# A change to a kernel

A Trainium2 kernel in raw Bass. Each change is traced through the code before it is run; then its result is given, and at the end why.

## The inputs

From the reference program:

~~~python
kernel_name = 'mk_conv_preact_d4_conv_nchw16_r2_c6fa05'
~~~

The reference program's inputs, by name, type and shape:

~~~text
x: float32 [8, 16, 112, 112]
L0_conv_w_qkv: float32 [48, 16]
L0_conv_w_proj: float32 [16, 16]
L0_conv_b_proj: float32 [16]
L0_conv_rel_pos_h: float32 [7, 1]
L0_conv_rel_pos_w: float32 [7, 1]
L1_conv_weight: float32 [16, 144]
L2_conv_W: float32 [4, 4, 48, 48, 3, 3]
L2_conv_b: float32 [4, 4, 48]
L3_conv_weight_int8: float32 [16, 16, 3, 3]
L3_conv_scale_weight: float32 [16]
L3_conv_bias: float32 [16]
~~~

## The kernel

This version passes the check below. Parts that the changes do not touch are left out, as marked.

~~~python
import numpy as np
import concourse.bass as bass
from concourse import mybir
from contextlib import ExitStack
FP32 = mybir.dt.float32
BF16 = mybir.dt.bfloat16
ALU = mybir.AluOpType
ACT = mybir.ActivationFunctionType
AX = mybir.AxisListType
B, CH, H, W = 8, 16, 112, 112
PW = 4
WPX = PW * PW
BLK = 8
BROWS = H // 4
XW = W // 2
BP = BLK * CH
WROWS = BROWS // PW
CHUNK = PW * XW
NWIN = XW // PW
SUBS = 2
SW = NWIN // SUBS
NSUB = WROWS * SUBS
G = H // 2
HG = G // 2
XP = W + 2
EPS = 1e-5
COLS, ROWS = 4, 4
RIGHT, UP, DOWN = 0, 1, 2
NQ = 4
QG = G // NQ
QX = W // NQ
QN = QG * QX
# ... lines 33 to 38 left out
def has_single(col, row):
    return col == 0 or 0 < row < ROWS - 1
# ... lines 41 to 47 stand in the diff
    if out == UP:
        return ("pair", row - 1, 1)
    return ("half", HALF_OF[col, row]) if (col, row) in HALF_OF else ("pair", 3, 1)
# ... lines 51 to 70 left out
def units_in(m):
    return units_of(body_of(m))
# ... lines 73 to 79 stand in the diff
    def wrote(m, what, key):
        n[key] = n.get(key, 0) + n_dmas(key)
# ... lines 82 to 86 left out
        for (cell, late) in body_of(m):
# ... lines 88 to 94 left out
def halo_values(m, what):
# ... lines 96 to 98 left out
    for (key, v), (_, v1) in zip(HALOS[0, what], HALOS[1, what]):
        for j in range(B - 2):
# ... lines 101 to 129 stand in the diff
    return sum(cell in shared_in(m) for cell, _, _ in units_in(m)[:end])
def vec_value(m, k):
    per = sum(cell in SHARED_MID for cell, _, _ in UNITS)
# ... lines 133 to 140 stand in the diff
        for _has, _at in ((has_pair, W_PAIR), (has_single, W_SINGLE)):
            if _has(*_c):
# ... lines 143 to 145 left out
def conv_block(nc, x, wqkv, wproj, bproj, rel_bias, w1, wc, bc, w3, sw3, b3, g_all, ident, out):
    ctx = ExitStack()
    with ctx:
        def sb(name, shape, dt=FP32):
            return ctx.enter_context(nc.sbuf_tensor(name, shape, dt))
        def sem(name):
            return ctx.enter_context(nc.semaphore(name))
# ... lines 153 to 155 left out
        P = [sb(f"pair{r}", [128, G, XP]) for r in range(ROWS)]
        S = [sb(f"half{k}", [128, HG, XP]) for k in range(3)]
        X2 = sb("stream2", [128, QG, W])
        X1 = sb("stream1", [128, QG, W])
        w_all = sb("w_cells", [128, W_ALL])
# ... lines 161 to 173 stand in the diff
        den = sb("softmax_sum", [BP, SW * WPX])
        att = sb("att", [BP, 3, CHUNK])
        st0 = sb("stats0", [BP, NQ, 6])
        st1 = sb("stats1", [BP, NQ, 6])
        st2 = sb("stats2", [128, NQ, 6])
        st3 = sb("stats3", [128, NQ, 6])
        mv0 = sb("meanvar0", [BP, 2])
        mv1 = sb("meanvar1", [BP, 2])
# ... lines 182 to 184 left out
        nm0 = sb("norm0", [BP, 4])
        nm1 = sb("norm1", [128, 4])
        nm2 = sb("norm2", [128, 4])
        nm3 = sb("norm3", [128, 4, B])
        dev1 = sb("deviation1", [BP, 1])
# ... lines 190 to 193 left out
        swF = sb("sw_last", [128, 2])
        conv_ps = ctx.enter_context(nc.psum_tensor("conv_banks", [128, 4, 512], FP32))
# ... lines 196 to 202 stand in the diff
            spare[0:BP, h * E_LEN:(h + 1) * E_LEN].rearrange("p (w a) -> p w a", w=SW) for h in range(2)]
        eye = spare[0:BP, 2 * E_LEN:2 * E_LEN + BP]
# ... lines 205 to 211 left out
        Q = [flat[3].bitcast(BF16)[:, t * G * XP:(t + 1) * G * XP].rearrange("p (g x) -> p g x", g=G)
             for t in range(2)]
        QH = [flat[4 + t].bitcast(BF16).rearrange("p (g x) -> p g x", g=G) for t in range(2)]
# ... lines 215 to 217 left out
        consts_in = sem("consts_in")
        zeroed = sem("zeroed")
# ... lines 220 to 226 stand in the diff
        vec_relu_done = sem("vec_relu_done")
        added = sem("added")
        finished = sem("finished")
        conv1_done = sem("conv1_done")
        added1 = sem("added1")
        moved = sem("moved")
        side_chain = sem("side_chain")
        conv1_chain = sem("conv1_chain")
        main_chain = sem("main_chain")
# ... lines 236 to 241 stand in the diff
        xn_ready = sem("xn_ready")
        qkv_done = sem("qkv_done")
# ... lines 244 to 247 left out
        first_chain = sem("first_chain")
# ... lines 249 to 252 left out
        proj_done = sem("proj_done")
        x1_ready = sem("x1_ready")
# ... lines 255 to 260 stand in the diff
        prm_in = sem("prm_in")
        amax_in = sem("amax_in")
# ... lines 263 to 270 left out
        q_halo = [[sem(f"q_halo{t}{h}") for h in range(2)] for t in range(2)]
        conv3_done = sem("conv3_done")
# ... lines 273 to 279 stand in the diff
        def unit_banks(k):
            return 2 * (k % 2)
        def unit_operands(k, cell, o, u, quarters):
            n = unit_banks(k)
            bias = 3 * CELLS.index(cell) + o
            key = out_place(*cell, o)
            far = has_single(*cell)
            for q in quarters:
# ... lines 288 to 295 left out
                if key[0] == "half":
                    dst = S[key[1]][64 * u:64 * u + 32, :, cols].rearrange("p (b g) j -> p b g j", b=2)
                else:
                    own = P[key[1]][32 * key[2]:32 * key[2] + 32, :, cols]
                    if far:
                        dst = own.rearrange("p (b g) j -> p b g j", b=2)[:, :, QG * u:QG * (u + 1), :]
# ... lines 302 to 350 stand in the diff
                    sp.wait_ge(conv_done, NS - 4)
                    sp.sem_inc(sp_held, 1)
                    sp.wait_ge(x3_stored, (B - 1) * 16)
                    load_last(0, 0, 4)
                    load_last(1, 4, B - 1)
# ... lines 356 to 358 left out
            def load_last(t, first, end):
                for i in range(first, end):
# ... lines 361 to 380 stand in the diff
                             (bp_sb[:], bproj), (w_c1[:], w1), (b_cell[:], bc),
# ... lines 382 to 396 stand in the diff
            sp.wait_ge(x3_stored, B * 16)
            load_last(1, B - 1, B)
# ... lines 399 to 431 left out
        def _(pool):
# ... lines 433 to 445 left out
            def rstd_of(i, k):
                rstd(i, k, (nm0, nm1, nm2)[k][:].rearrange("p (k n) -> p k n", n=1), 1)
            rstd_of(0, 0)
            n = 0
            for T in (P[0], P[2], P[3], *S, P[1]):
                rows = T.shape[1]
# ... lines 452 to 454 left out
                for at, g in (((32, 0), (96, rows - 1)) if rows == HG else
                              ((64, 0), (96, 0), (64, rows - 1), (96, rows - 1))):
# ... lines 457 to 468 stand in the diff
                for T in (Q[t], QH[t]):
                    n = clear(T[:, :, 0:XP:XP - 1], q_zeroed, n)
# ... lines 471 to 475 left out
        def _(act):
            def side_step(m, kind, k):
                i = m + 2
                if kind == "qkv":
                    act.wait_ge(qkv_done, i * WROWS + k + 1)
                    if isinstance(m, int) and m == -2:
                        act.wait_ge(first_weighted, SUBS * max(k - 1, 0))
                    else:
                        act.wait_ge(att_ready, i * NSUB + SUBS * max(k - 1, 0))
                    nc.scalar.activation(QKV[:, k % 2], side_ps[0:BP, :, 0:CHUNK], ACT.Copy
                                         ).then_inc(qkv_ready, 1)
                else:
                    act.wait_ge(scores_ready, i * NSUB + k + 1)
                    e = first_E[k % 4] if isinstance(m, int) and m == -2 else E[:, k % 2]
                    nc.scalar.activation(e, e, ACT.Exp).then_inc(exp_done, 1)
            def empty(m, k, cell, o, u):
                act.wait_ge(conv_done, unit_base(m) + k + (2 if cell == LAST and u == 0 else 1))
                if (cell, o, u) == ((0, 3), RIGHT, 0) and not (isinstance(m, int) and m < 0):
                    act.wait_ge(added, m + 1)
                if cell == LAST:
                    n = unit_banks(k)
                    bias = 3 * CELLS.index(cell) + o
                    dst = P[3][:, 1:1 + QG, 1 + 2 * QX * u:1 + 2 * QX * (u + 1)].rearrange("p g (b j) -> p b g j", j=QX)
                    src = conv_ps[:, n:n + 2, 0:QN].rearrange("p b (g j) -> p b g j", j=QX)
                    nc.scalar.activation(dst, src, ACT.Relu, bias=b_cell[:, bias:bias + 1]).then_inc(relu_done, 1)
                    return
                for dst, src, b_ap in unit_operands(k, cell, o, u, range(2 if cell in shared_in(m) else NQ)):
                    done = nc.scalar.activation(dst, src, ACT.Relu, bias=b_ap)
# ... lines 504 to 511 stand in the diff
            for j in range(NSUB):
                if j % SUBS == SUBS - 1 and j + 1 < NSUB:
                    side_step(-2, "qkv", (j + 1) // SUBS)
# ... lines 515 to 522 stand in the diff
            for t in range(2):
                act.wait_ge(xf_in[t], 4 * 16)
# ... lines 525 to 534 left out
        @block.tensor
        def _(pe):
# ... lines 537 to 547 stand in the diff
                    wait_halos(pe, i - 1, "conv1")
                    pe.wait_ge(qkv_ready, (i + 1) * WROWS + attending)
                else:
                    pe.wait_ge(added1, i * NQ + 1)
                pe.sem_inc(pe_held, 1)
                a, b = 2 * half, 2 * half + 1
                for xs in ((a, b), (b, a)):
                    for kx in range(3):
                        for s in range(NQ):
                            at = slice(64 * (s // 2), 64 * (s // 2) + 64)
                            xq = xs[s // 2]
                            rhs = S[INPUT[1]][at, QG * (s % 2):QG * (s % 2 + 1), QX * xq + kx:QX * (xq + 1) + kx]
                            done = nc.tensor.matmul(side_ps[32 * s:32 * s + 32, xq % 3, 0:QN],
                                                    w_c1[at, 32 * kx:32 * kx + 32], rhs, start=kx == 0, stop=kx == 2)
                done.then_inc(conv1_done, 1)
# ... lines 563 to 570 stand in the diff
                elif kind == "var1":
                    var_step(i, 1, mv1, ga[:], 128)
                elif kind == "mean2":
                    mean_step(m + 1, 2, mv2, ga[:], 128)
                elif kind == "var2":
                    var_step(m + 1, 2, mv2, ga[:], 128)
                elif kind == "conv1":
                    conv1(m + 1, 0 if isinstance(m, int) and m == B - 2 else 1, k)
                elif kind == "qkv":
                    pe.wait_ge(xn_ready, i * WROWS + k + 1)
                    pe.wait_ge(qkv_ready, i * WROWS + k)
                    if k and not (isinstance(m, int) and m == -2):
                        pe.wait_ge(added1, (m + 2) * NQ)
                    rhs = att[:, k % 3, :].rearrange("p (i w j) -> p w i j", i=PW, j=PW)
                    for o in range(3):
                        done = nc.tensor.matmul(side_ps[0:BP, o, 0:CHUNK], wq_sb[:, o, :], rhs, start=True, stop=True)
# ... lines 587 to 596 stand in the diff
                if first:
                    wait_halos(pe, m, cell, ("pair",))
                if not (isinstance(m, int) and m < 0 and k < 2):
                    pe.wait_ge(relu_done, unit_base(m) + k - 1)
# ... lines 601 to 623 left out
                if single and (first or not has_pair(*cell)):
                    pe.sem_inc(pe_held, 1)
                T = S[single_place(*cell)[1]] if single else None
                for kx in range(3) if single else []:
                    at = W_SINGLE[cell, o] + 32 * kx
                    for q in range(NQ):
                        for h in range(2):
                            rows = slice(64 * h, 64 * h + 64)
                            done = nc.tensor.matmul(conv_ps[32 * q:32 * q + 32, n + h, 0:QN], w_all[rows, at:at + 32],
                                                    T[rows, QG * u:QG * (u + 1), QX * q + kx:QX * (q + 1) + kx],
                                                    start=kx == 0 and not has_pair(*cell), stop=kx == 2)
                return done
# ... lines 636 to 643 stand in the diff
                    seen = cell
            pe.wait_ge(consts_in, N_CONST * 16)
            def first_sums(kind, j, done_sem):
                e = first_E[j % 4].rearrange("p w (a b) -> p (w a) b", b=WPX)
                for b in range(WPX):
                    done = nc.tensor.matmul(first_sum(kind, j), eye, e[:, :, b], start=b == 0, stop=b == WPX - 1)
                done.then_inc(done_sem, 1)
# ... lines 651 to 670 left out
                first_sums("num", j, first_num_done)
# ... lines 672 to 682 stand in the diff
            mean_step(0, 3, flat3, ga[:], 128, B)
# ... lines 684 to 687 left out
            for s in range(28):
                t, g = s // 14, 4 * (s % 14)
                if g % HG == 0:
                    pe.wait_ge(q_halo[t][g // HG], 8 * 16)
# ... lines 692 to 699 left out
        def _(dve):
            class Chain:
# ... lines 702 to 705 left out
                def inc(self, ins):
                    self.n += 1
                    return ins.then_inc(self.s, 1)
                def wait(self):
                    dve.wait_ge(self.s, self.i * self.per + self.n)
                def hold(self):
                    self.wait()
                    dve.sem_inc(held, 1)
                def end(self):
                    assert self.n == self.per, self.n
            side = Chain(side_chain, SIDE_CHAIN)
            second = Chain(conv1_chain, CONV1_CHAIN)
# ... lines 718 to 743 stand in the diff
                if k == 0:
                    dve.wait_ge(norm_sems[0]["norm_ready"], i + 1)
                    dve.sem_inc(held, 1)
# ... lines 747 to 761 stand in the diff
                    if cell not in cells:
                        continue
                    dve.wait_ge(conv_done, unit_base(m) + k + 1)
                    for dst, src, b_ap in unit_operands(k, cell, o, u, range(2, NQ)):
                        done = nc.vector.tensor_scalar(dst, src, b_ap, 0.0, ALU.add, ALU.max)
                    done.then_inc(vec_relu_done, 1)
            def products(i, j, ch, e):
                k, s = divmod(j, SUBS)
                if s == 0:
                    dve.wait_ge(qkv_ready, i * WROWS + k + 1)
# ... lines 772 to 787 left out
            def weigh(i, j):
# ... lines 789 to 797 left out
                side.wait()
                side.inc(nc.vector.tensor_tensor(e4, e4, v, ALU.mult))
                side.inc(nc.vector.reciprocal(den[:], den[:]))
                side.wait()
                side.inc(nc.vector.tensor_reduce(mx[:], ea, AX.X, ALU.add))
                side.wait()
# ... lines 804 to 814 stand in the diff
                    ch.inc(nc.vector.bn_stats(st[:, c, :], rows[:, c * QN:(c + 1) * QN]))
            def first_weigh(j):
                k, s = divmod(j, SUBS)
                lo, hi = s * SW * WPX, (s + 1) * SW * WPX
# ... lines 819 to 822 left out
            def first_divide(j):
                k, s = divmod(j, SUBS)
                lo, hi = s * SW * WPX, (s + 1) * SW * WPX
# ... lines 826 to 829 left out
                first.wait()
                nc.vector.tensor_tensor(att[:, k % 3, lo:hi], first_sum("num", j), den[:], ALU.mult).then_inc(att_ready, 1)
# ... lines 832 to 838 stand in the diff
                        if j == 0:
                            normalise_chunk(0, 0)
# ... lines 841 to 847 left out
                    if j >= 6 and j % SUBS == 0:
# ... lines 849 to 867 stand in the diff
                nc.vector.bn_aggr(mv2[:], st2[:].rearrange("p c k -> p (c k)")
                                  ).then_inc(norm_sems[2]["meanvar_ready"], 1)
                norm(i, 2, second, mv2, nm2[:, 3:4], nm2)
                normalise_stream(2, nm2, i)
                second.end()
            def finish(m, i):
                main_.start(i)
                dve.wait_ge(moved, i + 1)
                dve.sem_inc(held, 1)
                dve.wait_ge(relu_done, unit_base(m) + 1 + units_in(m).index((LAST, RIGHT, 1)))
                nc.vector.tensor_tensor(X2[:], P[3][:, 1:1 + QG, 1:W + 1], X2[:], ALU.add).then_inc(added, 1)
# ... lines 879 to 889 left out
            def move_stream(i):
                if not (isinstance(i, int) and i == 0):
                    dve.wait_ge(x3_stored, i * 16)
                nc.vector.tensor_copy(X2[:], X1[:]).then_inc(moved, 1)
            def body(m):
# ... lines 895 to 901 stand in the diff
                        empty(m, SHARED_LATE[-1:])
                        move_stream(m + 1)
                    else:
                        empty(m, SHARED_LAST)
                        finish(m, m)
# ... lines 907 to 944 stand in the diff
            last.start(0)
            f3 = all3[:].rearrange("p k b -> p (k b)")
            n3 = nm3[:].rearrange("p k b -> p (k b)")
            nc.vector.tensor_copy(nm3[:, 0, :], all3[:, 0, :]).then_inc(norm_sems[3]["meanvar_ready"], 1)
            norm(0, 3, last, f3[:, 0:2 * B], ext[:, 1, :], n3, B)
            dve.wait_ge(norm_sems[3]["norm_ready"], 1)
# ... lines 951 to 953 left out
            last.wait()
# ... lines 955 to 976 left out
            for t in range(2):
                for c in range(NQ):
                    v = VF[:, c * 14 * W:(c + 1) * 14 * W]
                    dve.wait_ge(v_ready, t * NQ + c + 1)
                    last.inc(nc.vector.tensor_scalar(v, v, 127.0, -127.0, ALU.min, ALU.max))
                    last.wait()
                    nc.vector.tensor_scalar(Q[t][:, 14 * c:14 * (c + 1), 1:W + 1], v.rearrange("p (g w) -> p g w", w=W),
                                            ROUND, ROUND, ALU.add, ALU.subtract).then_inc(q_ready, 1)
            for s in range(28):
                t, g = s // 14, 4 * (s % 14)
                xc = XF[t][:, g * W:(g + 4) * W]
# ... lines 988 to 994 stand in the diff
ROUND = 1.5 * 2.0 ** 23
SIDE_CHAIN = 2 * (NQ + 3) + NSUB * 7
# ... lines 997 to 1001 left out
        half, grp, s = (blk // 4, blk // 2 % 2, blk % 2) if kind == "pair" else (blk // 2 % 2, 0, blk % 2)
        ri = (-1, 2)[s] if half else s
        ch = 16 * chans[grp]
# ... lines 1005 to 1009 left out
def _arrays(a):
# ... lines 1011 to 1022 stand in the diff
    w1 = a["L1_conv_weight"].reshape(CH, CH, 3, 3)
    w1s = np.concatenate([_stationary(w1, 0, [0], kx, "single") for kx in range(3)], 1)
    wc = np.zeros((128, W_ALL), f)
    for kind, at in (("pair", W_PAIR), ("single", W_SINGLE)):
# ... lines 1027 to 1034 left out
        half, kx = q // 3, q % 3
# ... lines 1036 to 1065 left out
~~~

## The check

Each version is built for the chip and then run in the instruction-level simulator with its race detector on. The run must end, and the outputs must be finite and agree with the reference within bounds. A version can fail by a data race, a semaphore race, a deadlock, NaN or inf, wrong values, a read of memory that it has not written, or a refusal by the build. The simulator fills memory that was never written with NaN and refuses most reads of bytes that still belong to an earlier tile.

## Change 1, to the kernel above

~~~diff
--- before.py
+++ after.py
@@ -41,7 +41,7 @@
 CELLS = [(c, r) for c in range(COLS) for r in range(ROWS)]
 LAST = (COLS - 1, ROWS - 1)
 HALF_OF = {(0, 0): 1, (0, 1): 0, (0, 2): 1, (1, 0): 2, (1, 1): 0, (2, 0): 1, (2, 1): 0, (3, 0): 1, (3, 1): 0}
-INPUT = ("half", 2)
+INPUT = ("input", 2)
 def out_place(col, row, out):
     if out == RIGHT:
         return ("pair", row, 0)
@@ -73,7 +73,7 @@
 def unit_base(m):
     return 0 if isinstance(m, int) and m < 0 else m * NB + NF
 def n_dmas(key):
-    return 6 if key[0] == "half" else 2
+    return 2 if key[0] == "pair" else 6
 def count_halos():
     n = {}
     need = {}
@@ -101,29 +101,44 @@
             assert (key, v + j * (v1 - v)) in HALOS[j, what]
         got.append((key, m * (16 * (v1 - v)) + 16 * v))
     return got
-PE_FIRST = {0: [("mean0", 0), ("var0", 0), ("qkv", 0), ("conv1", 0), ("conv1", 1), ("mean2", 0), ("var2", 0), ("qkv", 1)],
-            6: [("proj", 0), ("qkv", 2)], 12: [("proj", 1), ("qkv", 3)], 19: [("proj", 2), ("qkv", 4)],
-            26: [("proj", 3), ("qkv", 5)], 31: [("proj", 4), ("qkv", 6)], 36: [("proj", 5)], 41: [("proj", 6)],
-            42: [("mean1", 0)], 43: [("var1", 0)]}
-PE_MID = {0: [("mean0", 0)], 1: [("var0", 0)], 2: [("qkv", 0)], 3: [("conv1", 0)], 6: [("conv1", 1)],
-          7: [("mean2", 0)], 8: [("var2", 0), ("qkv", 1)], 13: [("proj", 0), ("qkv", 2)],
-          18: [("proj", 1), ("qkv", 3)], 24: [("proj", 2), ("qkv", 4)], 34: [("proj", 3), ("qkv", 5)],
-          42: [("proj", 4), ("qkv", 6)], 47: [("proj", 5)], 51: [("proj", 6)], 52: [("mean1", 0)],
-          53: [("var1", 0)]}
-PE_LATE = {0: [("conv1", 0)], 1: [("conv1", 1)], 2: [("mean2", 0)], 3: [("var2", 0)]}
-ACT_FIRST = {0: [("qkv", 0), ("exp", 0), ("qkv", 1), ("exp", 1)], 4: [("exp", 2)], 5: [("qkv", 2)], 6: [("exp", 3)],
-             10: [("exp", 4)], 12: [("qkv", 3)], 13: [("exp", 5)], 17: [("exp", 6)], 19: [("qkv", 4)], 20: [("exp", 7)],
-             24: [("exp", 8)], 26: [("qkv", 5), ("exp", 9)], 29: [("exp", 10)], 31: [("qkv", 6), ("exp", 11)],
-             33: [("exp", 12)], 36: [("exp", 13)]}
-ACT_MID = {2: [("qkv", 0)], 3: [("exp", 0)], 8: [("qkv", 1), ("exp", 1)], 10: [("exp", 2)],
-          13: [("qkv", 2), ("exp", 3)], 16: [("exp", 4)], 18: [("qkv", 3)], 19: [("exp", 5)], 22: [("exp", 6)],
-          24: [("qkv", 4)], 25: [("exp", 7)], 32: [("exp", 8)], 34: [("qkv", 5)], 35: [("exp", 9)],
-          39: [("exp", 10)], 42: [("qkv", 6), ("exp", 11)], 45: [("exp", 12)], 47: [("exp", 13)]}
-SP_FIRST = {0: ["conv1", "input"], 42: ["x1"], 43: ["x"]}
-SP_MID = {3: ["conv1"], 11: ["input"], 34: ["x3"], 52: ["x1"], 53: ["x"]}
-SP_LATE = {0: ["conv1"], 3: ["input"], 34: ["x3"]}
+PE_FIRST = {0: [("qkv", 0, 0), ("conv1", 0, 0), ("conv1", 1, 0), ("mean2", 0, 0), ("var2", 0, 0), ("qkv", 1, 0)],
+            5: [("proj", 0, 0), ("qkv", 2, 0)], 12: [("proj", 1, 0), ("qkv", 3, 0)],
+            19: [("proj", 2, 0), ("qkv", 4, 0)], 26: [("proj", 3, 0), ("qkv", 5, 0)],
+            30: [("proj", 4, 0), ("qkv", 6, 0)], 35: [("proj", 5, 0)], 40: [("proj", 6, 0)],
+            41: [("mean1", 0, 0)], 42: [("var1", 0, 0), ("mean0", 0, 1)], 43: [("var0", 0, 1)],
+            45: [("qkv", 0, 1)], 46: [("conv1", 0, 1)], 47: [("conv1", 1, 1)], 48: [("mean2", 0, 1)],
+            49: [("var2", 0, 1)]}
+PE_MID = {0: [("qkv", 1, 0)], 4: [("proj", 0, 0), ("qkv", 2, 0)], 10: [("proj", 1, 0), ("qkv", 3, 0)],
+          27: [("proj", 2, 0), ("qkv", 4, 0)], 43: [("proj", 3, 0), ("qkv", 5, 0)],
+          48: [("proj", 4, 0), ("qkv", 6, 0)], 52: [("proj", 5, 0)], 57: [("proj", 6, 0)], 58: [("mean1", 0, 0)],
+          59: [("var1", 0, 0), ("mean0", 0, 1)], 60: [("var0", 0, 1)], 62: [("qkv", 0, 1)],
+          63: [("conv1", 0, 1)], 64: [("conv1", 1, 1)], 65: [("mean2", 0, 1)], 66: [("var2", 0, 1)]}
+PE_BEFORE = {0: [("qkv", 1, 0)], 4: [("proj", 0, 0), ("qkv", 2, 0)], 10: [("proj", 1, 0), ("qkv", 3, 0)],
+             27: [("proj", 2, 0), ("qkv", 4, 0)], 43: [("proj", 3, 0), ("qkv", 5, 0)],
+             48: [("proj", 4, 0), ("qkv", 6, 0)], 52: [("proj", 5, 0)], 57: [("proj", 6, 0)],
+             58: [("mean1", 0, 0)], 59: [("var1", 0, 0)], 63: [("conv1", 0, 1), ("conv1", 1, 1)],
+             64: [("mean2", 0, 1)], 65: [("var2", 0, 1)]}
+ACT_FIRST = {0: [("qkv", 0, 0), ("exp", 0, 0), ("qkv", 1, 0), ("exp", 1, 0)], 3: [("exp", 2, 0)],
+             5: [("qkv", 2, 0)], 6: [("exp", 3, 0)], 9: [("exp", 4, 0)], 11: [("qkv", 3, 0)],
+             12: [("exp", 5, 0)], 16: [("exp", 6, 0)], 19: [("qkv", 4, 0), ("exp", 7, 0)], 23: [("exp", 8, 0)],
+             26: [("qkv", 5, 0), ("exp", 9, 0)], 28: [("exp", 10, 0)], 30: [("qkv", 6, 0), ("exp", 11, 0)],
+             33: [("exp", 12, 0)], 35: [("exp", 13, 0)], 45: [("qkv", 0, 1)], 46: [("exp", 0, 1)]}
+ACT_MID = {0: [("qkv", 1, 0), ("exp", 1, 0)], 2: [("exp", 2, 0)], 4: [("qkv", 2, 0), ("exp", 3, 0)],
+           7: [("exp", 4, 0)], 10: [("qkv", 3, 0)], 11: [("exp", 5, 0)], 19: [("exp", 6, 0)],
+           26: [("qkv", 4, 0)], 27: [("exp", 7, 0)], 38: [("exp", 8, 0)], 43: [("qkv", 5, 0), ("exp", 9, 0)],
+           45: [("exp", 10, 0)], 48: [("qkv", 6, 0), ("exp", 11, 0)], 50: [("exp", 12, 0)], 53: [("exp", 13, 0)],
+           62: [("qkv", 0, 1)], 63: [("exp", 0, 1)]}
+ACT_BEFORE = {0: [("qkv", 1, 0), ("exp", 1, 0)], 2: [("exp", 2, 0)], 4: [("qkv", 2, 0), ("exp", 3, 0)],
+              7: [("exp", 4, 0)], 10: [("qkv", 3, 0)], 11: [("exp", 5, 0)], 19: [("exp", 6, 0)],
+              26: [("qkv", 4, 0)], 27: [("exp", 7, 0)], 38: [("exp", 8, 0)], 43: [("qkv", 5, 0), ("exp", 9, 0)],
+              45: [("exp", 10, 0)], 48: [("qkv", 6, 0), ("exp", 11, 0)], 50: [("exp", 12, 0)],
+              53: [("exp", 13, 0)]}
+SP_FIRST = {6: ["xb"], 40: ["xa"]}
+SP_MID = {4: ["xb"], 34: ["x3"], 52: ["xa"]}
+SP_BEFORE = {4: ["xb"], 34: ["x3"]}
+SP_LATE = {34: ["x3"]}
 SP_LAST = {NL - 4: ["last"]}
-SHARED_MID, SHARED_LATE, SHARED_LAST = [], [], []
+SHARED_MID, SHARED_LATE, SHARED_LAST = [(0, 0), (0, 1), (0, 2), (0, 3)], [(0, 0), (0, 1), (0, 2), (0, 3)], []
 def shared_in(m):
     return {-1: [], B - 2: SHARED_LATE, B - 1: SHARED_LAST}.get(m, SHARED_MID) if isinstance(m, int) else SHARED_MID
 def n_shared(m, end):
@@ -133,8 +148,8 @@
     if not isinstance(m, int):
         return m * per + n_shared(m, k + 1)
     return max(min(m, B - 2), 0) * per + (n_shared(B - 2, NB) if m == B - 1 else 0) + n_shared(m, k + 1)
-def sides(m, first, mid, late, last={}):
-    return {-1: first, B - 2: late, B - 1: last}.get(m, mid) if isinstance(m, int) else mid
+def sides(m, first, mid, before, late={}, last={}):
+    return {-1: first, B - 3: before, B - 2: late, B - 1: last}.get(m, mid) if isinstance(m, int) else mid
 W_PAIR, W_SINGLE, _n = {}, {}, 0
 for _c in CELLS:
     for _o in cell_outs(*_c):
@@ -161,13 +176,13 @@
         w_c1 = sb("w_conv1", [128, 3 * 32])
         b_cell = sb("b_cells", [128, 3 * len(CELLS)])
         wq_sb = sb("w_qkv_sb", [BP, 3, BP])
-        wp_sb = sb("w_proj_sb", [BP, BP])
+        wp_sb = sb("w_proj_sb", [BP, 2, 2, 128])
         bp_sb = sb("b_proj_sb", [BP, 1])
         relb = sb("rel_bias_sb", [BP, WPX * WPX])
         ga = sb("g_all_sb", [128, 128])
         minus_half = sb("minus_half", [128, B])
         XA = sb("x_block", [BP, BROWS * XW])
-        XB = sb("x1_block", [BP, BROWS * XW])
+        XB = sb("stream0", [128, QG, W])
         QKV = sb("qkv", [BP, 2, 3, CHUNK])
         E = sb("scores", [BP, 2, SW, WPX * WPX])
         mx = sb("score_max", [BP, SW * WPX])
@@ -196,7 +211,9 @@
         side_ps = ctx.enter_context(nc.psum_tensor("side_banks", [128, 3, 512], FP32))
         stat_ps = ctx.enter_context(nc.psum_tensor("stat_bank", [128, 512], FP32))
         relw = E[:, 0, 0, :]
-        STAT = stat_ps[:, 2 * CHUNK:512]
+        def stat(k):
+            return stat_ps[:, CHUNK + 16 * k:CHUNK + 16 * (k + 1)]
+        proj_ps = stat_ps[:, 0:CHUNK]
         E_LEN = SW * WPX * WPX
         spare = P[1][:].rearrange("p g x -> p (g x)")
         first_E = [E[:, 0], E[:, 1]] + [
@@ -220,7 +237,7 @@
         half_set = sem("half_set")
         relb_ready = sem("relb_ready")
         x_in = sem("x_in")
-        x1_in = sem("x1_in")
+        xb_in = sem("xb_in")
         w_in = sem("w_in")
         conv_done = sem("conv_done")
         relu_done = sem("relu_done")
@@ -236,6 +253,7 @@
         held = sem("held")
         sp_held = sem("sp_held")
         pe_held = sem("pe_held")
+        pool_held = sem("pool_held")
         norm_sems = [{n: sem(f"{n}{k}") for n in ("meanvar_ready", "mean_done", "spread_ready",
                                                   "var_done", "base_ready", "rstd_done", "norm_ready")}
                      for k in range(4)]
@@ -255,6 +273,7 @@
         c_ready = sem("c_ready")
         x3_stored = sem("x3_stored")
         halo = {("pair", r, g): sem(f"halo_{r}_{g}") for r in range(ROWS) for g in range(2)}
+        halo[INPUT] = sem("halo_input")
         halo |= {("half", k): sem(f"halo_half{k}") for k in range(3)}
         amax_ready = sem("amax_ready")
         prm_out = sem("prm_out")
@@ -273,7 +292,7 @@
         scaled = sem("scaled")
         summed = sem("summed")
         out_stored = sem("out_stored")
-        def wait_halos(eng, m, what, kinds=("pair", "half")):
+        def wait_halos(eng, m, what, kinds=("pair", "half", "input")):
             for key, value in halo_values(m, what):
                 if key[0] in kinds:
                     eng.wait_ge(halo[key], value)
@@ -302,49 +321,42 @@
                     else:
                         dst = own[:, HG * u:HG * (u + 1), :].rearrange("p (b g) j -> p b g j", b=2)
                 yield dst, conv_ps[at, n:n + 2, 0:QN].rearrange("p b (g j) -> p b g j", j=QX), b_ap
+        def send_half(eng, key):
+            T, s = S[key[1]], halo[key]
+            for at in (0, 64):
+                eng.dma_start(T[at + 32:at + 48, 1:HG], T[at + 16:at + 32, 0:HG - 1]).then_inc(s, 16)
+                eng.dma_start(T[at + 48:at + 64, 0:HG - 1], T[at:at + 16, 1:HG]).then_inc(s, 16)
+            eng.dma_start(T[96:112, 0], T[16:32, HG - 1]).then_inc(s, 16)
+            eng.dma_start(T[48:64, HG - 1], T[64:80, 0]).then_inc(s, 16)
         block = ctx.enter_context(nc.Block())
         @block.sync
         def _(sp):
             def load_x(i):
                 if not (isinstance(i, int) and i == 0):
-                    sp.wait_ge(x1_ready, i * WROWS)
+                    sp.wait_ge(xn_ready, i * WROWS)
                 for h in range(2):
                     for g in range(NQ):
                         at = 64 * h + 16 * g
                         sp.dma_start(XA[at:at + 16].rearrange("p (y w) -> p y w", w=XW),
                                      x[i][:, BROWS * g:BROWS * (g + 1), XW * h:XW * (h + 1)]).then_inc(x_in, 16)
-            def fetch_x1(i):
-                sp.wait_ge(x1_ready, (i + 1) * WROWS)
+            def load_xb(i):
                 if not (isinstance(i, int) and i == 0):
-                    sp.sem_inc(sp_held, 1)
-                    sp.wait_ge(moved, i)
+                    sp.wait_ge(added1, i * NQ)
                 for q in range(NQ):
                     for r in range(2):
-                        for h in range(2):
-                            at, src = 32 * q + 16 * r, XB[64 * h + 16 * q:64 * h + 16 * q + 16]
-                            sp.dma_start(X1[at:at + 16, :, XW * h:XW * (h + 1)],
-                                         src.rearrange("p (g r x) -> p g r x", r=2, x=XW)[:, :, r, :]).then_inc(x1_in, 16)
+                        at = 32 * q + 16 * r
+                        sp.dma_start(XB[at:at + 16], x[i].rearrange("c (q g r) w -> q r c g w", q=NQ, r=2)[q, r]
+                                     ).then_inc(xb_in, 16)
             def send_pair(key):
                 T, own, s = P[key[1]], 32 * key[2], halo[key]
                 at = 64 + own
                 sp.dma_start(T[at:at + 16, 1:G], T[own + 16:own + 32, 0:G - 1]).then_inc(s, 16)
                 sp.dma_start(T[at + 16:at + 32, 0:G - 1], T[own:own + 16, 1:G]).then_inc(s, 16)
-            def send_half(key):
-                T, s = S[key[1]], halo[key]
-                for at in (0, 64):
-                    sp.dma_start(T[at + 32:at + 48, 1:HG], T[at + 16:at + 32, 0:HG - 1]).then_inc(s, 16)
-                    sp.dma_start(T[at + 48:at + 64, 0:HG - 1], T[at:at + 16, 1:HG]).then_inc(s, 16)
-                sp.dma_start(T[96:112, 0], T[16:32, HG - 1]).then_inc(s, 16)
-                sp.dma_start(T[48:64, HG - 1], T[64:80, 0]).then_inc(s, 16)
             def side_step(m, kind):
-                if kind == "conv1":
-                    sp.wait_ge(c_ready, (m + 1) * 2 * NQ + NQ)
-                    send_half(INPUT)
-                elif kind == "input":
-                    sp.wait_ge(c_ready, (m + 1) * 2 * NQ + 2 * NQ)
-                    send_half(INPUT)
-                elif kind == "x1":
-                    fetch_x1(m + 2)
+                if kind == "xb":
+                    load_xb(m + 2)
+                elif kind == "xa":
+                    load_x(m + 3)
                 elif kind == "x3":
                     store_x3(m)
                 elif kind == "last":
@@ -361,20 +373,17 @@
                     o = 32 * (i % 4)
                     sp.dma_start(XF[t][o:o + 32].rearrange("p (q n) -> p q n", q=NQ),
                                  x3_dram[i].rearrange("(q p) n -> p q n", q=NQ)).then_inc(xf_in[t], 16)
-            def body(m, ahead):
+            def body(m):
                 for k, (cell, o, u) in enumerate(units_in(m)):
-                    for kind in sides(m, SP_FIRST, SP_MID, SP_LATE, SP_LAST).get(k, []):
-                        if kind != "x":
-                            side_step(m, kind)
-                        elif ahead:
-                            load_x(m + 3)
+                    for kind in sides(m, SP_FIRST, SP_MID, SP_BEFORE, SP_LATE, SP_LAST).get(k, []):
+                        side_step(m, kind)
                     if u == 1 and cell != LAST:
                         sp.wait_ge(relu_done, unit_base(m) + k + 1)
                         if cell in shared_in(m):
                             sp.sem_inc(sp_held, 1)
                             sp.wait_ge(vec_relu_done, vec_value(m, k))
                         key = out_place(*cell, o)
-                        send_half(key) if key[0] == "half" else send_pair(key)
+                        send_half(sp, key) if key[0] == "half" else send_pair(key)
             load_x(0)
             for dst, src in ((ga[:], g_all), (wq_sb[:], wqkv), (relb[:], rel_bias[0].partition_broadcast(BP)),
                              (relw, rel_bias[1].partition_broadcast(BP)), (wp_sb[:], wproj),
@@ -382,15 +391,15 @@
                              (swF[:, 0:1], sw3), (swF[:, 1:2], b3), (eye, ident)):
                 sp.dma_start(dst, src).then_inc(consts_in, 16)
             sp.dma_start(w_all[:], wc).then_inc(w_in, 16)
-            fetch_x1(0)
+            load_xb(0)
             load_x(1)
             sp.wait_ge(zeroed, N_ZERO)
-            body(-1, True)
+            body(-1)
             with sp.Fori(0, B - 3) as m:
-                body(m, True)
-            body(B - 3, False)
-            body(B - 2, False)
-            body(B - 1, False)
+                body(m)
+            body(B - 3)
+            body(B - 2)
+            body(B - 1)
             sp.wait_ge(conv_done, NS)
             sp.dma_start(w3f, w3).then_inc(w3_in, 16)
             store_x3(B - 1)
@@ -457,12 +466,25 @@
                     n = clear(T[at:at + 32, g, 1:XP - 1], zeroed, n)
             pool.wait_ge(zeroed, n)
             assert n == N_ZERO
+            def send_input(i, which):
+                pool.wait_ge(c_ready, i * 2 * NQ + (which + 1) * NQ)
+                pool.sem_inc(pool_held, 1)
+                send_half(pool, INPUT)
             rstd_of(0, 1)
-            with pool.Fori(0, B - 1) as b:
-                rstd_of(b + 1, 0)
+            send_input(0, 0)
+            rstd_of(1, 0)
+            with pool.Fori(0, B - 2) as b:
                 rstd_of(b, 2)
+                send_input(b, 1)
                 rstd_of(b + 1, 1)
+                send_input(b + 1, 0)
+                rstd_of(b + 2, 0)
+            rstd_of(B - 2, 2)
+            send_input(B - 2, 1)
+            rstd_of(B - 1, 1)
+            send_input(B - 1, 0)
             rstd_of(B - 1, 2)
+            send_input(B - 1, 1)
             pool.wait_ge(added, B)
             n = 0
             for t in range(2):
@@ -504,8 +526,8 @@
                 done.then_inc(relu_done, 1)
             def body(m):
                 for k, (cell, o, u) in enumerate(units_in(m)):
-                    for kind, j in sides(m, ACT_FIRST, ACT_MID, {}).get(k, []):
-                        side_step(m, kind, j)
+                    for kind, j, d in sides(m, ACT_FIRST, ACT_MID, ACT_BEFORE).get(k, []):
+                        side_step(m + d, kind, j)
                     empty(m, k, cell, o, u)
             act.wait_ge(consts_in, N_CONST * 16)
             side_step(-2, "qkv", 0)
@@ -515,8 +537,9 @@
                 side_step(-2, "exp", j)
             act.wait_ge(zeroed, N_ZERO)
             body(-1)
-            with act.Fori(0, B - 2) as m:
+            with act.Fori(0, B - 3) as m:
                 body(m)
+            body(B - 3)
             body(B - 2)
             body(B - 1)
             act.wait_ge(scales_ready, 1)
@@ -537,11 +560,11 @@
             def mean_step(i, k, mv, gmat, p, n=1):
                 s = norm_sems[k]
                 pe.wait_ge(s["meanvar_ready"], i + 1)
-                nc.tensor.matmul(STAT[0:p, 0:n], gmat, mv[:, 0:n], start=True, stop=True).then_inc(s["mean_done"], 1)
+                nc.tensor.matmul(stat(k)[0:p, 0:n], gmat, mv[:, 0:n], start=True, stop=True).then_inc(s["mean_done"], 1)
             def var_step(i, k, mv, gmat, p, n=1):
                 s = norm_sems[k]
                 pe.wait_ge(s["spread_ready"], i + 1)
-                nc.tensor.matmul(STAT[0:p, 0:2 * n], gmat, mv[:, 0:2 * n], start=True, stop=True
+                nc.tensor.matmul(stat(k)[0:p, 0:2 * n], gmat, mv[:, 0:2 * n], start=True, stop=True
                                  ).then_inc(s["var_done"], 1)
             def conv1(i, attending, half):
                 if half == 0:
@@ -563,8 +586,14 @@
             def side_step(m, kind, k):
                 i = m + 2
                 if kind == "mean0":
+                    if not (isinstance(i, int) and i == 0):
+                        pe.wait_ge(norm_sems[1]["spread_ready"], i)
+                        pe.sem_inc(pe_held, 1)
                     mean_step(i, 0, mv0, ga[:], BP)
                 elif kind == "var0":
+                    if not (isinstance(i, int) and i == 0):
+                        pe.wait_ge(norm_sems[1]["base_ready"], i)
+                        pe.sem_inc(pe_held, 1)
                     var_step(i, 0, mv0, ga[:], BP)
                 elif kind == "mean1":
                     mean_step(i, 1, mv1, ga[:], BP)
@@ -587,10 +616,14 @@
                     done.then_inc(qkv_done, 1)
                 else:
                     pe.wait_ge(att_ready, i * NSUB + SUBS * (k + 1))
-                    pe.wait_ge(x1_ready, i * WROWS + k)
-                    rhs = att[:, k % 3, :].rearrange("p (w i j) -> p i w j", i=PW, j=PW)
-                    nc.tensor.matmul(stat_ps[0:BP, 0:CHUNK], wp_sb[:], rhs, start=True, stop=True
-                                     ).then_inc(proj_done, 1)
+                    if not (isinstance(i, int) and i == 0 and k == 0):
+                        pe.wait_ge(x1_ready, i * WROWS + k)
+                    rhs = att[:, k % 3].rearrange("p (w g r j) -> p r g w j", g=2, r=2, j=PW)
+                    for h in range(2):
+                        dst = proj_ps.rearrange("p (g x) -> p g x", g=2)[:, :, XW * h:XW * (h + 1)]
+                        for r in range(2):
+                            done = nc.tensor.matmul(dst, wp_sb[:, h, r], rhs[:, r], start=r == 0, stop=r == 1)
+                    done.then_inc(proj_done, 1)
             def conv_unit(m, k, cell, o, u, first):
                 row = cell[1]
                 n = unit_banks(k)
@@ -636,8 +669,8 @@
             def body(m):
                 seen = None
                 for k, (cell, o, u) in enumerate(units_in(m)):
-                    for kind, j in sides(m, PE_FIRST, PE_MID, PE_LATE).get(k, []):
-                        side_step(m, kind, j)
+                    for kind, j, d in sides(m, PE_FIRST, PE_MID, PE_BEFORE).get(k, []):
+                        side_step(m + d, kind, j)
                     if cell == (0, 0) and cell != seen:
                         wait_halos(pe, m, "input")
                     conv_unit(m, k, cell, o, u, cell != seen).then_inc(conv_done, 1)
@@ -672,11 +705,14 @@
             side_step(-2, "proj", WROWS - 1)
             side_step(-2, "mean1", 0)
             side_step(-2, "var1", 0)
+            side_step(-1, "mean0", 0)
+            side_step(-1, "var0", 0)
             pe.wait_ge(zeroed, N_ZERO)
             pe.wait_ge(w_in, 16)
             body(-1)
-            with pe.Fori(0, B - 2) as m:
+            with pe.Fori(0, B - 3) as m:
                 body(m)
+            body(B - 3)
             body(B - 2)
             body(B - 1)
             flat3 = all3[:].rearrange("p k b -> p (k b)")
@@ -718,26 +754,32 @@
             first = Chain(first_chain, 0)
             main_ = Chain(main_chain, MAIN_CHAIN)
             last = Chain(last_chain, 0)
-            def norm(i, k, ch, mv, dev, nm, n=1):
+            def centre(i, k, ch, mv, dev, n=1):
                 s = norm_sems[k]
-                p, po = mv.shape[0], nm.shape[0]
+                p = mv.shape[0]
                 dve.wait_ge(s["mean_done"], i + 1)
-                ch.inc(nc.vector.tensor_tensor(dev, mv[:, 0:n], STAT[0:p, 0:n], ALU.subtract))
+                ch.inc(nc.vector.tensor_tensor(dev, mv[:, 0:n], stat(k)[0:p, 0:n], ALU.subtract))
                 ch.wait()
                 ch.inc(nc.vector.tensor_tensor(dev, dev, dev, ALU.mult))
                 ch.wait()
                 nc.vector.tensor_tensor(mv[:, n:2 * n], mv[:, n:2 * n], dev, ALU.add).then_inc(s["spread_ready"], 1)
+            def spread(i, k, ch, nm, n=1):
+                s = norm_sems[k]
+                po = nm.shape[0]
                 dve.wait_ge(s["var_done"], i + 1)
-                ch.inc(nc.vector.tensor_copy(nm[:, 0:n], STAT[0:po, 0:n]))
-                nc.vector.tensor_scalar(nm[:, n:2 * n], STAT[0:po, n:2 * n], EPS, None, ALU.add
+                ch.inc(nc.vector.tensor_copy(nm[:, 0:n], stat(k)[0:po, 0:n]))
+                nc.vector.tensor_scalar(nm[:, n:2 * n], stat(k)[0:po, n:2 * n], EPS, None, ALU.add
                                         ).then_inc(s["base_ready"], 1)
                 dve.wait_ge(s["rstd_done"], i + 1)
                 ch.wait()
                 nc.vector.scalar_tensor_tensor(nm[:, 3 * n:4 * n], nm[:, 0:n], -1.0, nm[:, 2 * n:3 * n],
                                                ALU.mult, ALU.mult).then_inc(s["norm_ready"], 1)
-            def block_stats(k, X, st, mv, ch):
+            def norm(i, k, ch, mv, dev, nm, n=1):
+                centre(i, k, ch, mv, dev, n)
+                spread(i, k, ch, nm, n)
+            def block_stats(k, rows, st, mv, ch):
                 for c in range(NQ):
-                    ch.inc(nc.vector.bn_stats(st[:, c, :], X[:, c * QN:(c + 1) * QN]))
+                    ch.inc(nc.vector.bn_stats(st[:, c, :], rows[:, c * QN:(c + 1) * QN]))
                 ch.hold()
                 nc.vector.bn_aggr(mv[:], st[:].rearrange("p c k -> p (c k)")).then_inc(norm_sems[k]["meanvar_ready"], 1)
             def normalise_chunk(i, k):
@@ -747,15 +789,16 @@
                 dve.wait_ge(proj_done, i * WROWS + max(k - 2, 0))
                 nc.vector.tensor_scalar(att[:, k % 3], XA[:, k * CHUNK:(k + 1) * CHUNK], nm0[:, 2:3], nm0[:, 3:4],
                                         ALU.mult, ALU.add).then_inc(xn_ready, 1)
-            def normalise_stream(n, nm, i):
+            def normalise_stream(n, nm, i, last_read=None):
+                X = (XB, X1)[n - 1]
                 dve.wait_ge(norm_sems[n]["norm_ready"], i + 1)
-                if n == 1:
+                if n == 1 and last_read is not None:
                     dve.sem_inc(held, 1)
-                    dve.wait_ge(x1_in, (i + 1) * N_FETCH * 16)
+                    dve.wait_ge(conv_done, last_read)
                 for q in range(NQ):
                     at = slice(32 * q, 32 * q + 32)
                     h, lo = q // 2, QG * (q % 2)
-                    nc.vector.tensor_scalar(S[INPUT[1]][64 * h:64 * h + 32, lo:lo + QG, 1:W + 1], X1[at], nm[at, 2:3],
+                    nc.vector.tensor_scalar(S[INPUT[1]][64 * h:64 * h + 32, lo:lo + QG, 1:W + 1], X[at], nm[at, 2:3],
                                             nm[at, 3:4], ALU.mult, ALU.add).then_inc(c_ready, 1)
             def empty(m, cells):
                 for k, (cell, o, u) in enumerate(units_in(m)):
@@ -804,11 +847,12 @@
                 nc.vector.tensor_tensor(att[:, k % 3, lo:hi], mx[:], den[:], ALU.mult).then_inc(att_ready, 1)
             def residual(i, k):
                 dve.wait_ge(proj_done, i * WROWS + k + 1)
-                if k == 0 and not (isinstance(i, int) and i == 0):
-                    dve.wait_ge(x1_in, i * N_FETCH * 16)
-                at = slice(k * CHUNK, (k + 1) * CHUNK)
-                nc.vector.scalar_tensor_tensor(XB[:, at], stat_ps[0:BP, 0:CHUNK], bp_sb[:, 0:1], XA[:, at],
-                                               ALU.add, ALU.add).then_inc(x1_ready, 1)
+                if k == 0:
+                    dve.sem_inc(held, 1)
+                    dve.wait_ge(xb_in, (i + 1) * N_LOAD * 16)
+                rows = XB[:].rearrange("p g w -> p (g w)")[:, k * CHUNK:(k + 1) * CHUNK]
+                nc.vector.scalar_tensor_tensor(rows, proj_ps, bp_sb[:, 0:1], rows, ALU.add, ALU.add
+                                               ).then_inc(x1_ready, 1)
             def stream_stats(ch, X, st):
                 rows = X[:].rearrange("p g w -> p (g w)")
                 for c in range(NQ):
@@ -832,7 +876,7 @@
             def first_attention():
                 first.start(0)
                 dve.wait_ge(x_in, N_LOAD * 16)
-                block_stats(0, XA, st0, mv0, first)
+                block_stats(0, XA[:], st0, mv0, first)
                 norm(0, 0, first, mv0, nm0[:, 3:4], nm0)
                 for j in range(NSUB + 2):
                     if j < NSUB:
@@ -849,19 +893,29 @@
                         residual(0, (j - 6) // SUBS)
                 residual(0, WROWS - 2)
                 first_divide(NSUB - 1)
-                to_stream(0, first)
-            def to_stream(i, ch):
+                turn(0, first, None, True)
+            def turn(i, ch, last_read, more):
                 residual(i, WROWS - 1)
                 dve.wait_ge(x1_ready, (i + 1) * WROWS)
-                block_stats(1, XB, st1, mv1, ch)
-                norm(i, 1, ch, mv1, dev1[:], nm1)
+                block_stats(1, XB[:].rearrange("p g w -> p (g w)"), st1, mv1, ch)
+                if more:
+                    dve.wait_ge(x_in, (i + 2) * N_LOAD * 16)
+                    block_stats(0, XA[:], st0, mv0, ch)
+                centre(i, 1, ch, mv1, dev1[:])
+                if more:
+                    centre(i + 1, 0, ch, mv0, nm0[:, 3:4])
+                spread(i, 1, ch, nm1)
+                normalise_stream(1, nm1, i, last_read)
+                if more:
+                    spread(i + 1, 0, ch, nm0)
+                    normalise_chunk(i + 1, 0)
             def add_conv1(i):
                 second.start(i)
                 for xq in range(NQ):
                     dve.wait_ge(conv1_done, i * 2 + xq // 2 + 1)
-                    own = X1[:, :, QX * xq:QX * (xq + 1)]
+                    cols = slice(QX * xq, QX * (xq + 1))
                     src = side_ps[:, xq % 3, 0:QN].rearrange("p (g j) -> p g j", j=QX)
-                    nc.vector.tensor_tensor(own, src, own, ALU.add).then_inc(added1, 1)
+                    nc.vector.tensor_tensor(X1[:, :, cols], src, XB[:, :, cols], ALU.add).then_inc(added1, 1)
                 dve.wait_ge(added1, (i + 1) * NQ)
                 stream_stats(second, X1, st2)
                 second.hold()
@@ -895,7 +949,6 @@
                 early, late = isinstance(m, int) and m < 0, isinstance(m, int) and m >= B - 2
                 if late:
                     if m < B - 1:
-                        normalise_stream(1, nm1, m + 1)
                         add_conv1(m + 1)
                         empty(m, SHARED_LATE[:-1])
                         finish(m, m)
@@ -907,38 +960,36 @@
                     return
                 i = m + 2
                 side.start(i - 1)
-                dve.wait_ge(x_in, (i + 1) * N_LOAD * 16)
-                block_stats(0, XA, st0, mv0, side)
-                norm(i, 0, side, mv0, nm0[:, 3:4], nm0)
-                normalise_chunk(i, 0)
-                normalise_stream(1, nm1, m + 1)
                 scores(i, 0, side, E[:, 0], mx)
-                if early:
-                    add_conv1(m + 1)
+                add_conv1(m + 1)
                 for j in range(NSUB):
                     if j % SUBS == 0 and j // SUBS + 1 < WROWS:
                         normalise_chunk(i, j // SUBS + 1)
                     if j + 1 < NSUB:
                         scores(i, j + 1, side, E[:, (j + 1) % 2], mx)
                     weigh(i, j)
-                    if j == 0 and not early:
-                        add_conv1(m + 1)
                     if not early:
+                        if 4 <= j < 8:
+                            empty(m, SHARED_MID[j - 4:j - 3])
                         if j == 6:
                             finish(m, m)
-                    if j == 8:
+                    if j == 9:
                         move_stream(m + 1)
                     if j > SUBS and j % SUBS == 1:
                         residual(i, j // SUBS - 1)
-                to_stream(i, side)
-                side.end()
+                last_read = unit_base(m) + 1 + units_in(m).index(((1, 1), RIGHT, 1))
+                more = not (isinstance(m, int) and m == B - 3)
+                turn(i, side, last_read, more)
+                if more:
+                    side.end()
             dve.wait_ge(consts_in, N_CONST * 16)
             nc.vector.tensor_tensor(relb[:], relb[:], relw, ALU.add).then_inc(relb_ready, 1)
             dve.wait_ge(relb_ready, 1)
             first_attention()
             body(-1)
-            with dve.Fori(0, B - 2) as m:
+            with dve.Fori(0, B - 3) as m:
                 body(m)
+            body(B - 3)
             body(B - 2)
             body(B - 1)
             dve.wait_ge(main_chain, B * MAIN_CHAIN)
@@ -988,7 +1039,6 @@
                 dve.wait_ge(scaled, s + 1)
                 nc.vector.tensor_tensor(xc, conv_ps[:, s % 4, 0:4 * W], xc, ALU.add).then_inc(summed, 1)
 N_CONST = 11
-N_FETCH = 4 * NQ
 N_LOAD = 2 * NQ
 N_ZERO = 5 * ROWS + 3 * 3
 N_QZERO = 8
@@ -1011,12 +1061,14 @@
     f = np.float32
     x = a["x"]
     wqkv = np.zeros((BP, 3, BP), f)
-    wproj = np.zeros((BP, BP), f)
+    wproj = np.zeros((BP, 2, 2, 128), f)
     for k in range(BLK):
         s = slice(k * CH, (k + 1) * CH)
         for o in range(3):
             wqkv[s, o, s] = a["L0_conv_w_qkv"][o * CH:(o + 1) * CH].T
-        wproj[s, s] = a["L0_conv_w_proj"].T
+        for r in range(2):
+            at = 32 * (k % NQ) + 16 * r
+            wproj[s, k // NQ, r, at:at + CH] = a["L0_conv_w_proj"].T
     grid = np.stack(np.meshgrid(np.arange(PW), np.arange(PW), indexing="ij")).reshape(2, -1)
     idx = grid[:, :, None] - grid[:, None, :] + (PW - 1)
     rel = np.stack([a["L0_conv_rel_pos_h"][idx[0].ravel(), 0], a["L0_conv_rel_pos_w"][idx[1].ravel(), 0]])
~~~

### Trace

1. The diff in order.
 - `INPUT` becomes `("input", 2)`: still `S[2]`, new semaphore `halo_input`; `n_dmas` stays 6.
 - Schedules become `(kind, k, d)` with a BEFORE table for B-3; `SHARED_MID` and `SHARED_LATE` get four cells.
 - `wp_sb` goes from `[BP, BP]` to `[BP, 2, 2, 128]`; `XB` becomes `[128, QG, W]`.
 - `stat(k)` and `proj_ps` split the stat bank.
 - SP gets `load_xb` with `xb_in`; Pool sends the input halos.
 - PE: mean0/var0 one image ahead, proj as four matmuls. DVE: `centre`/`spread`, `turn`, reordered body. ACT, PE, DVE loops run B-3 trips, then `body(B - 3)`.
 - Host `wproj` is repacked.

2. Stat bank. CHUNK = 4*56 = 224, so `proj_ps` is columns 0..223 and `stat(3)` ends at 288, inside 512. Can PE write `stat(0)` while DVE reads `stat(1)`? mean0 for image i waits `spread_ready`[1] >= i, the last read in `centre(i-1, 1)`. var0 waits `base_ready`[1] >= i, after both reads in `spread`. mean2 waits a DVE increment later in the same queue. For proj k, `x1_ready >= i*WROWS + k` puts residual k-1 before it. The reads are ordered.

3. Projection layout. Block k sits at 64h+16g, so k = 4h+g. The host writes `wproj[s, k // NQ, r, 32*(k % NQ)+16*r]`, which is h, q and r. Row inside the chunk is 2g+r, and `load_xb` splits rows as `(q g r)`: row 28q+2G+r with G = 2*chunk+g. A residual slice of 224 is two G rows, matching `(g x)`. The rhs has 2*14*4 = 112 columns, dst 2*56 = 112. Does the start at h=1 damage h=0? The h=0 group has ended, and the Trainium skill's PSUM page says `first_mm` clears bits and not data, so h=0 survives.

4. Loads. `load_x`: images 0, 1, then m+3 for m = -1 .. B-4, giving 2 .. B-1. `load_xb`: 0, then m+2 for m = -1 .. B-3, giving 1 .. B-1. Each is 8 DMAs, `N_LOAD` = 8. DVE waits `x_in` for i+2 images in `turn(i)`, at most B. XA is now read only by stats and `normalise_chunk`, and `load_x` waits `xn_ready >= i*7`. XB is overwritten after `added1 >= i*4`, its last read. The counts agree.

5. Input halos. Pool runs rstd(0,1), send(0,0), rstd(1,0), then per b: rstd(b,2), send(b,1), rstd(b+1,1), send(b+1,0), rstd(b+2,0); b = B-3 gives rstd(B-1,0), and the tail covers the rest. DVE's `turn` does spread 1, `normalise_stream(1)`, spread 0: the same order, so no cycle. send(i,0) waits `c_ready` 8i+4, send(i,1) 8i+8. From image 1 on, `normalise_stream(1)` rewrites S[2] only after `last_read`, the (1,1) RIGHT unit. Whether RIGHT is last in `cell_outs` is in left-out lines.

6. conv1. In BEFORE, m+d = B-2, attending = 0, the wait is `qkv_ready >= B*7`, which is reached. Elsewhere (i+1)*7+1 comes from qkv(0), with d = 0 at unit 0 of `PE_FIRST` and d = 1 otherwise, scheduled before conv1. side_ps bank 0 is reused after `added1 >= 4i+1`. DVE does `add_conv1` at the top of the next body, after its `turn`, which needs only PE steps up to 60 and 62. This closes.

7. Chain counts. `SIDE_CHAIN` = 2*(4+3)+14*7. A body with `more` does two `block_stats` (8), two `centre` (4), two `spread` (2) = 14. At B-3 it is short, but `end()` is skipped there and nothing waits on the total later.

8. Shared cells. DVE empties (0,0)..(0,3) at j = 4..7, needing exp 4..7 at ACT units 7, 11, 19, 27; `finish` at j = 6 precedes (0,3) at j = 7, as P[3] needs. ACT and DVE take quarters 0,1 and 2,3, which are different quadrants; the skill's PSUM page measures those clean. The unit order that excludes a deadlock is in left-out lines.

9. Space, since `wp_sb` grows by 1536 bytes per partition. SBUF page: 224 KiB active less 16 KiB scratch, about 208 KiB = 212992 bytes.
 - pairs 4*56*114*4 = 102144; halves 3*28*114*4 = 38304; sum 140448.
 - stream1/2 12544 → 152992. XA and XB 12544 → 165536.
 - `w_all`: RIGHT 12, UP 9, DOWN 9 over columns 0..2 plus 4 in column 3 = 34 outputs, i.e. 68 units, which fits a schedule entry at 66. Single ones by `has_single`: 10+12+2 = 24; pairs taken as columns 1..3: 24. 48*96*4 = 18432 → 183968.
 - QKV 5376 → 189344. E 2*7*256*4 = 14336 → 203680. att 2688 → 206368. mx, den 896 → 207264.
 - wq 1536, wp 2048, relb 1024, ga 512 → 212384.
 - w_conv1 384, b_cells 192, stats 384, minus_half 32, bias 4 → 213380.
 - mv, nm, dev, swF and the like: at least 200 more.

10. Is the old total consistent with the limit? 213380 - 1536 = 211844, plus a few hundred, is below 212992. So the passing kernel fits with under 1 KiB spare, and the new one is above by roughly 600 bytes or more. No printed allocation shrinks: `XB` stays 1568 floats (28*56 = 14*112). The old code also places `relw` inside `E` and `eye` inside `spare`, which fits a kernel short of room. `has_pair` and some allocations are left out, so the sum rests on the 48 weight groups, and the skill's limit is marked approximate.

11. Weighing. Synchronisation, counts and layout close on the printed lines, apart from the unit order in steps 5 and 8. The enlarged `w_proj_sb` pushes the total past about 208 KiB, which would be met before any instruction runs. The forecast is a refusal for space, with real doubt because the margin is small and part of the sum is inferred.

Verdict before the run: the build refuses it (chance of passing: 48 in 100).

### Result

The version passed the check. It also gave the right result on a Trainium2 chip.

## Why change 1 passed

A near version failed with a data race:

~~~text
PsumBankConflict: PSUM bank conflict (core 0): DVE READ(stat_bank) and the earlier PE WRITE(stat_bank) both use PSUM bank 7, partitions 0-31, and nothing orders them: the earlier instruction is PE instruction #505 and engine DVE is only synchronized with PE instructions through #503.
Prior Instruction I-3641 :  PE Matmult wait:S[spread_ready0]>=2 out=[dt.float32@stat_bank_set+224:[[512, 128], [1, 2]]] in=[dt.float32@meanvar0_set:[[2, 128], [1, 2]], dt.float32@g_all_sb_set:[[128, 128], [1, 128]]] start_tensor_calc=True stop_tensor_calc=True tile_size=(128, 128) tile_position=(0, 0)  update:S[var_done0]++1
[cut]
~~~

From that version to this one:

~~~diff
--- before.py
+++ after.py
@@ -42,5 +42,5 @@
 LAST = (COLS - 1, ROWS - 1)
 HALF_OF = {(0, 0): 1, (0, 1): 0, (0, 2): 1, (1, 0): 2, (1, 1): 0, (2, 0): 1, (2, 1): 0, (3, 0): 1, (3, 1): 0}
-INPUT = ("half", 2)
+INPUT = ("input", 2)
 def out_place(col, row, out):
     if out == RIGHT:
@@ -74,5 +74,5 @@
     return 0 if isinstance(m, int) and m < 0 else m * NB + NF
 def n_dmas(key):
-    return 6 if key[0] == "half" else 2
+    return 2 if key[0] == "pair" else 6
 def count_halos():
     n = {}
@@ -102,6 +102,5 @@
         got.append((key, m * (16 * (v1 - v)) + 16 * v))
     return got
-PE_FIRST = {
-            0: [("mean0", 0, 0), ("var0", 0, 0), ("qkv", 0, 0), ("conv1", 0, 0), ("conv1", 1, 0), ("mean2", 0, 0), ("var2", 0, 0), ("qkv", 1, 0)],
+PE_FIRST = {0: [("qkv", 0, 0), ("conv1", 0, 0), ("conv1", 1, 0), ("mean2", 0, 0), ("var2", 0, 0), ("qkv", 1, 0)],
             5: [("proj", 0, 0), ("qkv", 2, 0)], 12: [("proj", 1, 0), ("qkv", 3, 0)],
             19: [("proj", 2, 0), ("qkv", 4, 0)], 26: [("proj", 3, 0), ("qkv", 5, 0)],
@@ -275,4 +274,5 @@
         x3_stored = sem("x3_stored")
         halo = {("pair", r, g): sem(f"halo_{r}_{g}") for r in range(ROWS) for g in range(2)}
+        halo[INPUT] = sem("halo_input")
         halo |= {("half", k): sem(f"halo_half{k}") for k in range(3)}
         amax_ready = sem("amax_ready")
@@ -293,5 +293,5 @@
         summed = sem("summed")
         out_stored = sem("out_stored")
-        def wait_halos(eng, m, what, kinds=("pair", "half")):
+        def wait_halos(eng, m, what, kinds=("pair", "half", "input")):
             for key, value in halo_values(m, what):
                 if key[0] in kinds:
~~~

It holds because each image from 1 on gets exactly one mean0/var0 pair on PE; image 0's calls are in left-out lines. Image 1 gets its pair from `side_step(-1, "mean0", 0)` and `side_step(-1, "var0", 0)` before `body(-1)`. Image 2 gets it from `PE_FIRST` units 42 and 43 with d = 1, and images 3 to B-1 from `PE_MID` units 59 and 60. `PE_BEFORE` has none. DVE's `centre` and `spread` consume one of each per image, behind `mean_done` and `var_done`.

The near version kept `("mean0", 0, 0), ("var0", 0, 0)` at the head of `PE_FIRST[0]`, so image 1's pair was issued twice. It also kept the input halos on the `("half", 2)` semaphore, which the message does not concern. The message names a matmul waiting `spread_ready0>=2`, writing at `stat_bank_set+224`, which is `stat(0)`, and raising `var_done0`. That is var0 of image 1. DVE was ordered only through #503. Likely #503 is the first var0 and #505 the second. The duplicate's guards `spread_ready[1] >= 1` and `base_ready[1] >= 1`, and its wait on `spread_ready0`, were met already by the time the first pair was consumed, so nothing held it off DVE's reads.

The rule, from the message and the PSUM page, is that two engines on one bank and quadrant need an order even at different columns. Separate `stat(k)` columns do not supply it.

The trace in hindsight. Steps 9 to 11 went wrong. Step 9 took "48 weight groups" for `w_all` although `W_ALL` and `has_pair` are not printed, and took a limit the page gives as "≈208 KiB" as exact. Step 10 then used the same sum to say the old kernel "fits with under 1 KiB spare", which tests nothing. The additions themselves recount correctly, so an inferred width, or the limit applied, is false for this build; the run does not tell which. What the diff prints is a growth of 1536 bytes in one buffer, `XB` staying at 6272 bytes, and no total that can be formed. That supports no refusal.

Step 2 closed the order of `stat(0)` against `stat(1)` correctly, but only for one pair per image. No step counted how often PE issues mean0/var0, the risk that the near version's run shows. The printed prologue calls and the three PE tables give that count for images 1 to B-1.

To carry over. When a matmul step is moved one image ahead across a prologue and schedule tables, count its issues per image against the consumer's waits, since a leftover copy passes guards that are already met and writes a PSUM bank being read. A space sum with an inferred buffer width and a rounded limit should not carry a forecast.
